# A change to a kernel

A Trainium2 kernel in raw Bass. Each change is traced through the code before it is run; then its result is given, and at the end why.

## The inputs

From the reference program:

~~~python
kernel_name = 'mk_flamingo_gated_d1_seqx_r4_893e5c'
~~~

The reference program's inputs, by name, type and shape:

~~~text
x: float32 [4, 512, 512]
itok_BxS_13_99985: int32 [4, 512]
ctx_2048: float32 [4, 512, 512]
g_xattn: float32 [1]
g_ffn: float32 [1]
L0_ffn_gate_W: float32 [6, 512]
L0_ffn_W1: float32 [6, 512, 352]
L0_ffn_b1: float32 [6, 352]
L0_ffn_W2: float32 [6, 352, 512]
L0_ffn_b2: float32 [6, 512]
~~~

## The kernel

This version passes the check below. Parts that the changes do not touch are left out, as marked.

~~~python
from contextlib import ExitStack
import math
import concourse.bass as bass
from concourse import mybir
FP32 = mybir.dt.float32
FP32R = mybir.dt.float32r
BF16 = mybir.dt.bfloat16
FP16 = mybir.dt.float16
I32 = mybir.dt.int32
U32 = mybir.dt.uint32
ALU = mybir.AluOpType
ACT = mybir.ActivationFunctionType
AX_X = mybir.AxisListType.X
P = 128
# ... lines 15 to 23 left out
class Chain:
# ... lines 25 to 30 left out
    def wait(self, count, apart=False):
        if apart:
            wait_apart(self.engine, self.sem, count, self.counted)
        else:
            self.engine.wait_ge(self.sem, count)
    def run(self, ins, apart=False):
        self.wait(self.sign(ins), apart)
def flamingo_kernel(nc, x, ids, ctx, g_xattn, g_ffn, gate_w, w1, b1, w2, b2, out):
    B, S, D = x.shape
    E = ctx.shape[0]
    F1 = ctx.shape[1]
    NE, _, F2 = w1.shape
    N = B * S
    KD = D // P
    DS = D + 2
    KF1 = F1 // P
    IDC = N // P
# ... lines 48 to 54 stand in the diff
    AHEAD = 4
    TT = S // P
    EARLY = TT + E - 1
    PREP = TILES - 7
    LATER = TILES - E
    BY_ACT = (0, 1)
    BY_DVE = tuple(n for n in range(E * KD) if n not in BY_ACT)
    FC = -(-F2 // P)
    MA = F2 - (FC - 1) * P
# ... lines 64 to 69 stand in the diff
    PARTS = [slice(0, KD * P), slice(KD * P, W1N), slice(W1N, WN)]
    EXPERT_IDS = VOCAB // E
    assert N <= 2048 and AHEAD == E and E + 1 == RING - 1
    assert EARLY < RING + 2 and TILES - 7 > EARLY + 2 and F1 == D and MA % 32 == 0 and FC == 3 and 2 * LW == P and B >= 2
    x_rows = x.rearrange("b s d -> (b s) d")
    x1_rows = nc.dram_tensor("x1_scratch", [N + TILES * P, DS], FP32, kind="Internal").ap()
    with ExitStack() as stack:
        def sb(name, shape, dt=FP32):
            return stack.enter_context(nc.sbuf_tensor(name, shape, dt))
        def sem(name):
            return stack.enter_context(nc.semaphore(name))
        banks = [stack.enter_context(nc.psum_tensor(f"bank{i}", [P, 512], FP32)) for i in range(8)]
        hT_ps, aT_ps, y_ps, z_ps = banks[0:4]
        t_ps, hid_ps, o_ps = banks[0:2], (z_ps, y_ps), banks[4:8]
        weights = (nc.sbuf_base + 31) // 32 * 32
        w_raw = [sb(f"w_raw{s}", [P, WN]) for s in range(2)]
        w_hi = [sb(f"w_hi{s}", [P, WN], FP32R) for s in range(2)]
        w_lo = [sb(f"w_lo{s}", [P, WN], FP32R) for s in range(2)]
        h = sb("h", [P, D])
# ... lines 89 to 93 left out
        ident = sb("ident", [P, P])
        neg_ident = sb("neg_ident", [P, P], FP32R)
        ones = sb("ones", [P, P])
        act_last = sb("act_last", [P, S])
        X1B = TT * DS
        CTX = E * KD * F1 * 4
        FIRST = [TT * D * 4, 2 * S * 4, KD * S * 4, KD * S * 4, X1B * 4]
# ... lines 101 to 106 left out
        raw_ctx = at("raw_ctx", [P, E, KF1, D], FP32, 2 * CTX)
        place = [2 * CTX + sum(FIRST[:i]) for i in range(len(FIRST))]
        h2 = at("h2", [P, TT * D], FP32, place[0])
        act = at("act", [P, 2, S], FP32, place[1])
        h2T_hi0 = at("h2T_hi0", [P, KD * S], FP32R, place[2])
        h2T_lo0 = at("h2T_lo0", [P, KD * S], FP32R, place[3])
        x1_even = at("x1_even", [P, X1B], FP32, place[4])
        w_lo1 = weights + 5 * WN * 4
# ... lines 115 to 125 left out
        def mix_bank(b):
            return t_ps[1] if b else o_ps[0]
        def rest_of(tensor, start, stop):
            return tensor[:, PARTS[1]].rearrange("p (k f) -> p k f", k=KD)[:, :, start:stop]
        def part_of(tensor, piece, s=0):
            if piece == 1:
                return rest_of(tensor, 0, P + LW if s else REST)
            if piece == 0:
                return tensor[:, PARTS[0]].rearrange("p (k f) -> p k f", k=KD)
            return tensor[:, PARTS[2]]
        def h2T_of(b, k):
            place = slice((b % 2) * (KD * S) + k * S, (b % 2) * (KD * S) + (k + 1) * S)
            if b == 0:
                place = slice(k * S, (k + 1) * S)
                return h2T_hi0[:, place], h2T_lo0[:, place]
            return ctx_hi[:, place], ctx_lo[:, place]
        gw_rows = nc.alloc_sbuf_tensor_at("gw_rows", [NE, D], FP32, offset=w_lo1 + 2 * KD * P * 4)
        b1_rows = nc.alloc_sbuf_tensor_at("b1_rows", [NE, 4 * P], FP32, offset=w_lo1 + 2 * KD * P * 4 + D * 4)
        tables = sb("tables", [P, TABLES * NE])
        gwT = tables[:, 0:KD * NE].rearrange("p (k e) -> p k e", e=NE)
        b2_rows = sb("b2_rows", [P, D])
# ... lines 147 to 153 left out
        def table(*shape):
            start = used[0]
            used[0] = start + math.prod(shape)
            assert used[0] <= WN - D
            flat = w_raw[0][:, start:used[0]]
# ... lines 159 to 167 left out
        ones_h = sb("ones_h", [P, P], BF16)
# ... lines 169 to 195 left out
        DIGITS = 2
        tile_hot = w_raw[0][:, 0:IDC * DIGITS * LATER // 2].bitcast(FP16).rearrange("p (c g j) -> p c g j", g=DIGITS, j=LATER)
        slot_hot = w_raw[1][:, 0:IDC * P // 2].bitcast(FP16).rearrange("p (c s) -> p c s", s=P)
        FIRST_AT = IDC * P // 2
        first_hot = w_raw[1][:, FIRST_AT:FIRST_AT + IDC * DIGITS * E // 2].bitcast(FP16).rearrange(
# ... lines 201 to 236 left out
        iota_made, ones_made, consts_made = sem("iota_made"), sem("ones_made"), sem("consts_made")
# ... lines 238 to 264 left out
        hi_done = [sem(f"hi_done{s}") for s in range(2)]
        lo_done = [sem(f"lo_done{s}") for s in range(2)]
        hid_done, gelu_done, a2_ready = sem("hid_done"), sem("gelu_done"), sem("a2_ready")
# ... lines 268 to 275 left out
        def b1_of(s, c, rows, e):
            place = (KD + s * FC + c) * NE
            return tables[rows, place:place + NE][:, bass.ds(e, 1)]
        primed = (o_taken, out_stored, gelu_done, a2_ready)
# ... lines 280 to 287 left out
        def _(sp):
# ... lines 289 to 299 left out
            def load_experts(b):
                wait_apart(sp, gate_ready, b + 1, waited)
                full = (FC - 1) * P
                chosen = [sp.value_load(top_idx[0:1, s:s + 1], min_val=0, max_val=NE - 1) for s in range(2)]
                one, two = chosen
                first, second = w_raw
# ... lines 306 to 309 left out
                def w2_blocks(e, start):
                    return w2[bass.ds(e, 1), start:start + full].rearrange("o (c p) d -> p (o c) d", p=P)
                last = slice(W1N + (FC - 1) * D, WN)
                blocks = [raw[:, W1N:W1N + (FC - 1) * D].rearrange("p (c d) -> p c d", d=D) for raw in w_raw]
                if b > 0:
                    sp.wait_ge(lo_done[0], len(PARTS) * b)
                sp.dma_start(part_of(first, 0), w1_cols(one, 0, P)).then_inc(w1_here[0], 16)
                sp.dma_start(rest_of(first, 0, P + MA), w1_cols(one, P, F2)).then_inc(w1_rest_here[0], 16)
                sp.dma_start(rest_of(first, P + MA, REST), w1_cols(two, 0, MB)).then_inc(w1_rest_here[0], 16)
                sp.dma_start(blocks[0], w2_blocks(one, 0)).then_inc(w2_here[0], 16)
                sp.dma_start(first[0:MA, last], w2_rows(one, full, F2)).then_inc(w2_here[0], 16)
                sp.dma_start(first[MA:P, last], w2_rows(two, 0, MB)).then_inc(w2_here[0], 16)
                if b > 0:
                    sp.wait_ge(lo_done[1], len(PARTS) * b)
                sp.dma_start(part_of(second, 0), w1_cols(two, MB, MB + P)).then_inc(w1_here[1], 16)
                sp.dma_start(rest_of(second, 0, P + LW), w1_cols(two, MB + P, F2)).then_inc(w1_rest_here[1], 16)
                sp.dma_start(blocks[1], w2_blocks(two, MB)).then_inc(w2_here[1], 16)
                for half in range(2):
                    sp.dma_start(second[half * LW:(half + 1) * LW, last], w2_rows(two, F2 - LW, F2)).then_inc(w2_here[1], 16)
                for e, rows in ((one, (64, 65, 96)), (two, (66, 67, 97))):
                    for row in rows:
                        sp.dma_start(b2_rows[row:row + 1, :], b2[bass.ds(e, 1), :]).then_inc(w2_here[1], 16)
            def store(b):
                for t in range(TT):
                    wait_apart(sp, o_taken, TT * b + t + 2, waited)
                    sp.dma_start(out.rearrange("b s d -> (b s) d")[bass.ds(b * S + t * P, P), :],
                                 x1_of(b, t * DS, D)).then_inc(out_stored, 16)
# ... lines 337 to 341 left out
            load_experts(0)
            sp.wait_ge(tiles_landed, TILES)
            for b in range(0, B - 1):
                wait_apart(sp, h2_ready, TT * b + TT, waited)
                wait_apart(sp, out_stored, 16 * TT * b + 1, waited)
                load_x1(b + 1)
                load_experts(b + 1)
                store(b)
            store(B - 1)
            wait_primed(sp, out_stored, 16 * TT * B)
        @block.gpsimd
        def _(pool):
# ... lines 354 to 361 stand in the diff
            chain = Chain(pool, pool_step, waited)
            chain.at = 1
            pool.memset(b1_rows[:, 0:MA], 0.0).then_inc(b1_padded, 1)
            pool.memset(b1_rows[:, MA + F2:4 * P], 0.0).then_inc(b1_padded, 1)
            pool.memset(b2_rows[:, :], 0.0).then_inc(pads_made, 1)
            pool.wait_ge(part_made, 1)
            for column, row in ((0, 64), (2, 65), (1, 66), (3, 67)):
                pool.tensor_scalar(bias_mask[:, column:column + 1], part[:, 0:1], float(row), None, ALU.is_equal).then_inc(masks_made, 1)
            for column in range(2):
                pool.tensor_scalar(bias_mix[:, column:column + 1], part[:, 0:1], float(96 + column), None, ALU.is_equal).then_inc(masks_made, 1)
            pool.wait_ge(masks_made, 6)
            pool.tensor_tensor(bias_mask[:, 0:2], bias_mask[:, 0:2], bias_mix[:, 0:2], ALU.add).then_inc(masks_made, 1)
# ... lines 374 to 376 left out
            def gather(j, r):
                pool.indirect_dma_start(x_ring[:, r * DS:r * DS + D], None, x_rows,
# ... lines 379 to 398 left out
            def by_expert(values):
                return values.unsqueeze(2).to_broadcast([P, E, IDC])
            pool.wait_ge(ext_made, 1)
            run(pool.tensor_tensor(own_tile[:, :], rank[:, :], pslot[:, :], ALU.subtract))
# ... lines 403 to 405 left out
            run(pool.tensor_tensor(starts[:, :], ends[:, :], ntile[:, :], ALU.subtract))
            run(pool.tensor_tensor(shift[:, :], starts[:, E:2 * E], ends[:, 0:E], ALU.subtract))
# ... lines 408 to 426 left out
                    pool.wait_ge(scattered[r - 1], 16 * k + 16)
                    pool.sem_inc(tiles_landed, 1)
                    gather(j + RING - 1, r - 1)
            for j in range(LOOPED + 1, TILES):
                scatter(j, j % RING)
                landed(j - 1)
                if j + RING - 1 < TILES:
                    gather(j + RING - 1, (j - 1) % RING)
                if j + AHEAD < TILES:
                    inverse_root(j + AHEAD)
            landed(TILES - 1)
        @block.vector
# ... lines 439 to 444 stand in the diff
            dve.wait_ge(part_made, 1)
            dve.tensor_scalar(ident[:, :], col[:, :], part[:, 0:1], None, ALU.is_equal).then_inc(consts_made, 1)
            dve.tensor_scalar(below[:, :], col[:, :], part[:, 0:1], None, ALU.is_gt).then_inc(consts_made, 1)
            dve.tensor_scalar(neg_ident[:, :], col[:, :], part[:, 0:1], -1.0, ALU.is_equal, ALU.mult).then_inc(consts_made, 1)
            dve.wait_ge(ones_made, 2)
            dve.tensor_scalar(early[:, :], ones[:, :], part[:, 0:1], float(S // IDC), ALU.mult, ALU.is_lt).then_inc(consts_made, 1)
            dve.tensor_copy(col_h[:, :], col[:, :]).then_inc(tables_made, 1)
            dve.memset(eps_row[:, 0:1], 0.0).then_inc(tables_made, 1)
            dve.memset(eps_row[:, 1:2], EPS).then_inc(tables_made, 1)
            dve.tensor_copy(slot[:, :], slot_i[:, :]).then_inc(tables_made, 1)
            dve.memset(least[:, 0, :], 1.0).then_inc(tables_made, 1)
            dve.memset(least[:, E, :], 0.0).then_inc(tables_made, 1)
# ... lines 457 to 464 left out
            run(dve.tensor_tensor(member[:, :, :], least[:, 0:E, :], least[:, 1:E + 1, :], ALU.subtract))
# ... lines 466 to 468 left out
            run(dve.tensor_tensor_scan(scan0[:, 1:1 + E * IDC], ones[:, 0:E * IDC], flat, 0.0, ALU.mult, ALU.add))
# ... lines 470 to 473 left out
            def by_expert(values):
                return values.unsqueeze(2).to_broadcast([P, E, IDC])
            ranked = chain.sign(dve.scalar_tensor_tensor(base[:, :], prefix, -1.0, scan0[:, 0:E * IDC:IDC], ALU.add, ALU.subtract))
# ... lines 477 to 495 left out
            firsts = chain.sign(dve.scalar_tensor_tensor(first_hot[:, :, 1, :], rank[:, :].unsqueeze(2).to_broadcast([P, IDC, E]), float(P),
# ... lines 497 to 501 left out
            dve.tensor_tensor(first_hot[:, :, 0, :], first_hot[:, :, 1, :], token_h[:, :].unsqueeze(2).to_broadcast([P, IDC, E]),
                              ALU.mult).then_inc(first_hot_done, 1)
            chain.wait(tiles)
            run(dve.tensor_tensor(ntile[:, E:2 * E], ntile[:, E:2 * E], ntile[:, 0:E], ALU.subtract))
            dve.tensor_tensor_scan(ends[:, :], ones[:, 0:2 * E], ntile[:, :], float(E), ALU.mult, ALU.add).then_inc(ext_made, 1)
            def rows_of(place, bank, size, signal):
                run(dve.scalar_tensor_tensor(unused[:, place], bank[:, size:2 * size], 1.0, slot[:, place], ALU.subtract, ALU.mult))
                run(dve.tensor_tensor(rows_f[:, place], bank[:, 0:size], unused[:, place], ALU.subtract))
                dve.tensor_scalar(get_rows[:, place], rows_f[:, place], float(N - 1), None, ALU.min).then_inc(signal, 1)
                dve.tensor_copy(put_rows[:, place], rows_f[:, place]).then_inc(signal, 1)
            dve.wait_ge(first_rows_done, 1)
            rows_of(slice(0, E), aT_ps, E, first_routed)
            def ring_row(j, start, size):
                return x_ring[:, bass.ds((j % RING) * DS + start, size)]
            def rows_statistics(j):
                dve.wait_ge(gathered[j % RING], 16 * (j // RING) + 16)
                run(dve.bn_stats(stats1[:, :], ring_row(j, 0, D)), apart=True)
                run(dve.bn_aggr(mv1[:, :], stats1[:, :]))
                dve.tensor_scalar(ve1[:, :], mv1[:, 1:2], EPS, None, ALU.add).then_inc(ve_ready, 1)
            def residual(j, bank=y_ps):
                dve.wait_ge(y_done, j + 1)
                place = ring_row(j, 0, D)
                dve.scalar_tensor_tensor(place, bank[:, :], tg[:, 0:1], place, ALU.mult, ALU.add).then_inc(y_taken, 1)
                wait_apart(dve, y_taken, j + 1, waited)
                run(dve.bn_stats(stats2[:, :], ring_row(j, 0, D)), apart=True)
                run(dve.bn_aggr(mv2[:, :], stats2[:, :]))
                dve.tensor_tensor(ring_row(j, D, 2), mv2[:, :], eps_row[:, :], ALU.add).then_inc(x1_ready, 1)
            def normalise(j):
                dve.wait_ge(rstd_ready, j + 1)
                at_least(dve, hT_done, j)
                dve.tensor_scalar(h[:, :], ring_row(j, 0, D), mv1[:, 0:1], rstd1[:, :],
                                  ALU.subtract, ALU.mult).then_inc(h_ready, 1)
            def h_low(j):
                dve.wait_ge(hT_hi_done, j + 1)
                hi, lo = hT_of(j)
                dve.tensor_tensor(lo[:, :, :].rearrange("p k t -> p (k t)"), hT_bank(j)[:, :],
                                  hi[:, :, :].rearrange("p k t -> p (k t)").bitcast(FP32),
                                  ALU.subtract).then_inc(hT_lo_done, 1)
            def a_low(j, bank=aT_ps, hi=aT_hi, lo=aT_lo):
                dve.wait_ge(aT_hi_done, j + 1)
                dve.tensor_tensor(lo[:, :, :].rearrange("p k t -> p (k t)"), bank[:, :],
                                  hi[:, :, :].rearrange("p k t -> p (k t)").bitcast(FP32),
                                  ALU.subtract).then_inc(aT_lo_done, 1)
# ... lines 545 to 547 left out
            def ctx_low(n):
                dve.wait_ge(ctx_hi_done, n + 1)
                dve.tensor_tensor(ctx_lo[:, n * F1:(n + 1) * F1], o_ps[n % 4][:, :],
                                  ctx_hi[:, n * F1:(n + 1) * F1].bitcast(FP32), ALU.subtract).then_inc(ctx_lo_done, 1)
# ... lines 552 to 570 left out
            tiled = chain.sign(dve.tensor_tensor(ones_part, col_h[:, E:TILES].unsqueeze(1).to_broadcast([P, IDC, LATER]),
                                                 ptile[:, :].unsqueeze(2).to_broadcast([P, IDC, LATER]), ALU.is_equal))
            dve.wait_ge(ext_made, 1)
            ended_by = chain.sign(dve.tensor_tensor(ended[:, :, :], col[:, E:TILES].unsqueeze(2).to_broadcast([P, LATER, 2 * E]),
                                                    ends[:, :].unsqueeze(1).to_broadcast([P, LATER, 2 * E]), ALU.is_ge))
            chain.wait(tiled)
            dve.tensor_tensor(tile_hot[:, :, 0, :], ones_part, token_h[:, :].unsqueeze(2).to_broadcast([P, IDC, LATER]),
# ... lines 578 to 591 left out
            rows_of(slice(E, TILES), o_ps[0], LATER, routed)
            ctx_low(15)
            for j in range(2, PREP):
# ... lines 595 to 601 left out
            def ffn_normalise(b, ts=range(TT)):
                at_least(dve, h2T_done, KD * b)
                for t in ts:
                    dve.wait_ge(x1_here[t], 16 * b + 16)
                    dve.tensor_scalar(h2[:, t * D:(t + 1) * D], x1_of(b, t * DS, D), x1_of(b, t * DS + D, 1),
                                      x1_of(b, t * DS + D + 1, 1), ALU.subtract, ALU.mult).then_inc(h2_ready, 1)
            def ffn_h_low(b, banks, ks=range(KD)):
                for k in ks:
                    dve.wait_ge(h2T_hi_done, KD * b + k + 1)
                    hi, lo = h2T_of(b, k)
                    dve.tensor_tensor(lo, banks[k % len(banks)][:, :], hi.bitcast(FP32),
                                      ALU.subtract).then_inc(h2T_lo_done, 1)
            def scale_logits(b):
                dve.wait_ge(logit_done, b + 1)
                run(dve.tensor_scalar(logit[:, :], t_ps[0][0:1, 0:NE], 1.0 / S, None, ALU.mult))
                dve.tensor_reduce(neg_max[:, :], logit[:, :], AX_X, ALU.max, negate=True).then_inc(neg_max_ready, 1)
            def choose(b):
                dve.wait_ge(expo_done, b + 1)
                run(dve.reciprocal(einv[:, :], esum[:, :]))
# ... lines 621 to 626 stand in the diff
                run(dve.tensor_copy(mix1[:, 2:4].bitcast(FP32R), mix1[:, 0:2]))
                dve.tensor_tensor(mix1[:, 4:6], mix1[:, 0:2], mix1[:, 2:4], ALU.subtract).then_inc(mix1_ready, 1)
            def spread_mix(b):
                dve.wait_ge(mix_spread, b + 1)
                spread, at = mix_bank(b), (b % 2) * 3
                dve.tensor_copy(mix[:, at:at + 2], spread[:, 0:2])
                dve.tensor_copy(mix[0:MA, at + 2:at + 3], spread[0:MA, 0:1])
                dve.tensor_copy(mix[MA:P, at + 2:at + 3], spread[MA:P, 1:2])
                run(dve.tensor_tensor(bias_mix[LW:P, :], spread[LW:P, 2:6], bias_mask[LW:P, :], ALU.mult))
                dve.tensor_reduce(bias_of[LW:P, b % 2:b % 2 + 1], bias_mix[LW:P, :], AX_X, ALU.add).then_inc(mix_ready, 1)
            def split_low(b, s, piece):
                dve.wait_ge(hi_done[s], len(PARTS) * b + piece + 1)
                raw, hi, lo = w_raw[s], w_hi[s], w_lo[s]
                if s == 0 or piece == 0:
                    dve.tensor_tensor(part_of(lo, piece), part_of(raw, piece), part_of(hi, piece).bitcast(FP32),
                                      ALU.subtract).then_inc(lo_done[s], 1)
                elif piece == 1:
                    dve.tensor_tensor(rest_of(hi, P + LW, REST), rest_of(raw, P, P + LW), rest_of(hi, P, P + LW).bitcast(FP32),
                                      ALU.subtract)
# ... lines 646 to 666 stand in the diff
                run(dve.tensor_scalar(a2_hi[0:LW, c, :], src, w, None, ALU.mult))
                dve.tensor_scalar(a2_lo[0:LW, c, :], src, w, None, ALU.mult)
# ... lines 669 to 675 stand in the diff
                    dve.wait_ge(mix_ready, b + 1)
                src = act[:, c % 2, :] if c < FC - 1 else act_last[:, :]
                column = (b % 2) * 3 + (s if c < FC - 1 else 2)
                w = mix[:, column:column + 1]
                run(dve.tensor_scalar(a2_hi[:, c, :], src, w, None, ALU.mult))
                dve.scalar_tensor_tensor(a2_lo[:, c, :], src, w, a2_hi[:, c, :].bitcast(FP32),
                                         ALU.mult, ALU.subtract).then_inc(a2_ready, 1)
            def finish(b):
                for t in range(TT):
                    dve.wait_ge(o_done, TT * b + t + 1)
                    place = x1_of(b, t * DS, D)
                    dve.tensor_tensor(place, o_ps[t][:, :], place, ALU.add).then_inc(o_taken, 1)
            for j in range(PREP, TILES):
                if j == PREP + 5:
                    dve.wait_ge(masks_made, 7)
                    spread_mix(0)
                if j == PREP + 3:
                    scale_logits(0)
                a_low(j - 1)
# ... lines 695 to 700 stand in the diff
                if j + 2 < TILES:
                    rows_statistics(j + 2)
                if j < PREP + 2:
                    half_of_batch = TT // 2 * (j - PREP)
                    ffn_normalise(0, range(half_of_batch, half_of_batch + TT // 2))
                if j == PREP + 3:
                    choose(0)
                if PREP + 3 <= j:
                    ffn_h_low(0, o_ps, [j - PREP - 3])
                if j == PREP + 5:
                    split_low(0, 0, 0)
                    split_low(0, 0, 1)
                if j == TILES - 1:
                    split_low(0, 0, 2)
            a_low(TILES - 1, hT_ps, hT_hi, hT_lo)
# ... lines 716 to 737 stand in the diff
                        split_low(b + 1, 0, piece)
                finish(b)
            for b in range(0, B - 1):
                batch(b, True)
            batch(B - 1, False)
        @block.scalar
        def _(sc):
            sc.dma_start(gates_in[:, 0:1], g_xattn.rearrange("(o n) -> o n", o=1)).then_inc(gates_here, 16)
            sc.dma_start(gates_in[:, 1:2], g_ffn.rearrange("(o n) -> o n", o=1)).then_inc(gates_here, 16)
            sc.dma_start(gw_rows[:, :], gate_w).then_inc(gw_here, 16)
            sc.dma_start(b1_rows[:, MA:MA + F2], b1).then_inc(gw_here, 16)
            def h_high(j):
# ... lines 750 to 762 left out
            def ctx_high(n):
                sc.wait_ge(ctxT_done, n + 1)
                sc.activation(ctx_hi[:, n * F1:(n + 1) * F1], o_ps[n % 4][:, :], ACT.Copy).then_inc(ctx_hi_done, 1)
            def ctx_low_alone(n):
                sc.wait_ge(ctx_rest_done, BY_ACT.index(n) + 1)
                sc.activation(ctx_lo[:, n * F1:(n + 1) * F1], o_ps[n % 4][:, :], ACT.Copy).then_inc(ctx_lo_by_act, 1)
# ... lines 769 to 792 left out
            for j in range(2, PREP):
# ... lines 794 to 799 left out
                    sc.activation(h2T_of(b, k)[0], banks[k % len(banks)][:, :],
                                  ACT.Identity, accum_out=hsum[:, k:k + 1]).then_inc(h2T_hi_done, 1)
            def exponents(b):
                sc.wait_ge(neg_max_ready, b + 1)
                sc.activation(expo[:, :], logit[:, :], ACT.Exp, bias=neg_max[:, 0:1],
                              accum_out=esum[:, 0:1]).then_inc(expo_done, 1)
            def split_high(b, s, piece):
                here, each = ((w1_here[s], 16), (w1_rest_here[s], 16 * W1_REST_DMAS[s]), (w2_here[s], 16 * W2_DMAS[s]))[piece]
                sc.wait_ge(here, each * (b + 1))
                if b > 0:
                    wait_pair(sc, b - 1, s)
                if s == 1 and piece == 2:
# ... lines 812 to 818 stand in the diff
                    sc.activation(act[:, c % 2, :], hid_ps[k % 2][:, :], ACT.Gelu,
                                  bias=b1_of(s, c, slice(0, P), chosen[s])).then_inc(gelu_done, 1)
                elif s == 0:
                    sc.wait_ge(hid_done, 2 * FC * b + k + 1)
                    sc.activation(act_last[0:MA, :], hid_ps[k % 2][0:MA, :], ACT.Gelu, bias=b1_of(0, c, slice(0, MA), chosen[0]))
                    sc.activation(act_last[MA:P, :], hid_ps[k % 2][MA:P, :], ACT.Gelu,
                                  bias=b1_of(1, FC, slice(MA, P), chosen[1])).then_inc(gelu_done, 1)
                else:
                    sc.wait_ge(hid_done, 2 * FC * b + k + 1)
                    wait_primed(sc, a2_ready, (2 * b + 1) * FC + 1)
                    sc.activation(act[0:LW, 0, :], hid_ps[k % 2][LW:P, :], ACT.Copy).then_inc(half_copied, 1)
                    sc.wait_ge(folded, b + 1)
                    sc.activation(act_last[0:LW, :], act[0:LW, 0, :], ACT.Gelu,
                                  bias=b1_of(1, c, slice(0, LW), chosen[1])).then_inc(gelu_done, 1)
            for j in range(PREP, TILES):
# ... lines 834 to 839 left out
                if j == PREP + 2:
                    ffn_h_high(0, o_ps)
                if j == PREP + 3:
                    exponents(0)
                    bring_tables(ACT.Silu)
                if j == PREP + 5:
# ... lines 846 to 850 left out
            def batch(b, more):
                bring_tables(ACT.Gelu)
                wait_apart(sc, gate_ready, b + 1, waited)
                chosen = [sc.value_load(top_idx[0:1, s:s + 1], min_val=0, max_val=NE - 1) for s in range(2)]
                gelu_of(b, 0, 0, chosen)
                split_high(b, 1, 0)
                split_high(b, 1, 1)
                gelu_of(b, 0, 1, chosen)
                split_high(b, 1, 2)
                for c in range(2, FC):
                    gelu_of(b, 0, c, chosen)
                if more:
                    ffn_h_high(b + 1, t_ps)
# ... lines 864 to 870 stand in the diff
                        split_high(b + 1, 0, piece)
            for b in range(0, B - 1):
                batch(b, True)
            batch(B - 1, False)
        @block.tensor
        def _(pe):
# ... lines 877 to 884 stand in the diff
            pe.matmul(hT_ps[:, 0:E], below[:, :], rowcnt[:, :], start=True, stop=True)
            pe.matmul(hT_ps[:, E:2 * E], early[:, :], rowcnt[:, :], start=True, stop=True)
            pe.matmul(hT_ps[:, 2 * E:3 * E], ones_h[:, :], rowcnt[:, :], start=True, stop=True).then_inc(counts_done, 1)
            def spread_gates():
                pe.wait_ge(gates_here, 32)
                pe.matmul(z_ps[:, 0:2], ones[0:1, :], gates_in[0:1, :], start=True, stop=True).then_inc(tanh_in, 1)
            def turn_small_tables():
                pe.wait_ge(gw_here, 32)
                for k in range(KD):
                    pe.transpose(y_ps[:, k * NE:(k + 1) * NE], gw_rows[:, k * P:(k + 1) * P], ident[0:NE, 0:NE])
                pe.wait_ge(b1_padded, 2)
                starts = [MA, MA + P, MA + 2 * P, MA + MB, MA + MB + P, MA + MB + 2 * P, 0]
                for c, start in enumerate(starts):
                    last = pe.transpose(y_ps[:, (KD + c) * NE:(KD + c + 1) * NE], b1_rows[:, start:start + P], ident[0:NE, 0:NE])
                last.then_inc(gwT_done, 1)
            def invert(bank, slots, tiles, size):
                for c in range(IDC):
                    last = pe.matmul(bank[:, 0:DIGITS * size], slots[:, c, :],
                                     tiles[:, c].rearrange("p g j -> p (g j)"), start=(c == 0), stop=(c == IDC - 1))
                return last
            def split_product(dst, stationary, moving, first, last):
# ... lines 906 to 909 left out
                return pe.matmul(dst, s_lo, m_hi, start=False, stop=last)
            def transpose_h(j):
                pe.wait_ge(h_ready, j + 1)
                at_least(pe, hT_lo_done, j if j > 1 else 0)
                for k in range(KD):
                    last = pe.transpose(hT_bank(j)[:, k * P:(k + 1) * P], h[:, k * P:(k + 1) * P], ident[:, :])
                last.then_inc(hT_done, 1)
            def transpose_a(j, bank=aT_ps):
# ... lines 918 to 921 left out
                for k in range(KF1):
                    last = pe.transpose(bank[:, k * P:(k + 1) * P], a[:, k * P:(k + 1) * P], ident[:, :])
                last.then_inc(aT_done, 1)
            def expert_of(j):
                return j if j < E else pe.value_load(te_i[0:1, bass.ds(j - E, 1)], min_val=0, max_val=E - 1)
            def expert_product(e, dst, src_hi, src_lo, lo_done, count, first_wait=None, middle=None, between=None):
                def product(k, src, weights, first, last):
                    return pe.matmul(dst[:, :], src[:, k, :], weights[:, bass.ds(e * (KD * F1) + k * F1, F1)],
                                     start=first, stop=last)
# ... lines 931 to 938 left out
                pe.wait_ge(lo_done, count)
                for k in range(KD):
                    if between and k == KD - 1:
                        between()
                    last = product(k, src_lo, ctx_hi, False, k == KD - 1)
                return last
# ... lines 945 to 948 left out
            def first_product(j, e, middle=None):
# ... lines 950 to 956 left out
                hi, lo = hT_of(j)
                expert_product(e, z_bank(j), hi, lo, hT_lo_done, j + 1, low_context if j < E else None,
# ... lines 959 to 963 left out
            def transpose_ctx(n):
# ... lines 965 to 968 left out
                    pe.wait_ge(ctx_lo_by_act, by_act_until(n - 3))
                elif n >= 4:
                    pe.wait_ge(ctx_lo_done, by_dve_until(n - 3))
                for m in range(KF1):
                    last = pe.transpose(o_ps[n % 4][:, m * P:(m + 1) * P], raw_ctx[:, e, m, k * P:(k + 1) * P], ident[:, :])
                last.then_inc(ctxT_done, 1)
            def rest_of_ctx(n):
                pe.wait_ge(ctx_hi_done, n + 1)
                e, k = divmod(n, KD)
                for m in range(KF1):
                    pe.matmul(o_ps[n % 4][:, m * P:(m + 1) * P], raw_ctx[:, e, m, k * P:(k + 1) * P],
                              ident[:, :], is_transpose=True, start=(m == 0), stop=False)
                pe.matmul(o_ps[n % 4][:, :], neg_ident[:, :], ctx_hi[:, n * F1:(n + 1) * F1],
                          start=False, stop=True).then_inc(ctx_rest_done, 1)
            spread_gates()
            warm_up(WARM[1])
            transpose_ctx(0)
            transpose_ctx(1)
            transpose_ctx(2)
            rest_of_ctx(0)
            pe.wait_ge(slot_hot_done, IDC)
            pe.wait_ge(first_hot_done, 1)
            invert(aT_ps, slot_hot, first_hot, E).then_inc(first_rows_done, 1)
            transpose_ctx(3)
            rest_of_ctx(1)
            for n in range(4, 8):
                transpose_ctx(n)
            turn_small_tables()
            for n in range(8, 12):
                transpose_ctx(n)
            transpose_h(0)
# ... lines 1000 to 1010 left out
            invert(o_ps[0], slot_hot, tile_hot, LATER).then_inc(rows_done, 1)
# ... lines 1012 to 1019 left out
            for j in range(2, PREP):
                tile_step(j)
            def transpose_h2(b, ks):
                pe.wait_ge(h2_ready, TT * b + TT)
                for k in ks:
# ... lines 1025 to 1027 left out
                    for t in range(TT):
                        last = pe.transpose(t_ps[k % 2][:, t * P:(t + 1) * P],
                                            h2[:, t * D + k * P:t * D + (k + 1) * P], ident[:, :])
                    last.then_inc(h2T_done, 1)
            def transpose_first_h2():
                pe.wait_ge(h2_ready, TT)
                for k in range(KD):
                    for t in range(TT):
                        last = pe.transpose(o_ps[k][:, t * P:(t + 1) * P],
                                            h2[:, t * D + k * P:t * D + (k + 1) * P], ident[:, :])
                    last.then_inc(h2T_done, 1)
            def logits(b):
                if isinstance(b, int) and b == 0:
                    pe.wait_ge(h2T_hi_done, KD)
                    pe.wait_ge(hT_lo_done, PREP + 4)
                else:
                    pe.wait_ge(h2T_hi_done, KD * b + KD)
                    pe.wait_ge(h2T_lo_done, KD * b + KD - 1)
                for k in range(KD):
                    last = pe.matmul(t_ps[0][0:1, 0:NE], hsum[:, k:k + 1], gwT[:, k, :], start=(k == 0), stop=(k == KD - 1))
                last.then_inc(logit_done, 1)
            def spread_mix(b):
# ... lines 1050 to 1061 stand in the diff
                    if k < KD - 1:
                        pe.matmul(bank[:, :], both, h_hi, start=(k == 0), stop=False)
                    last = pe.matmul(bank[0:LW, :], high, h_lo, start=False, stop=False)
                    if k == KD - 1:
                        last = pe.matmul(bank[:, :], both, h_hi, start=False, stop=True)
                    return last
# ... lines 1068 to 1087 stand in the diff
                    for c in cs:
                        place = slice(W1N + c * D, W1N + (c + 1) * D)
# ... lines 1090 to 1100 stand in the diff
            for j in range(PREP, TILES):
                transpose_a(j - 1)
                if j == PREP + 3:
                    logits(0)
                first_product(j, e)
                if j == PREP + 3:
                    pe.wait_ge(neg_max_ready, 1)
                if j + 1 < TILES:
                    transpose_h(j + 1)
                    if j == PREP + 2:
                        transpose_first_h2()
                    second_product(j - 1, e_before)
                    e_before, e = e, expert_of(j + 1)
                else:
                    second_product(j - 1, e_before, lambda: transpose_a(TILES - 1, hT_ps))
                if j == PREP + 4:
# ... lines 1117 to 1122 left out
            pe.wait_ge(y_taken, TILES - 1)
            full = list(range(FC - 1))
            def batch(b, more):
                hidden(b, 0)
                output(b, 0, full)
                if more and b > 0:
                    transpose_h2(b + 1, (0, 1))
                output(b, 0, [FC - 1], range(0, TT // 2))
                if more:
                    transpose_h2(b + 1, (2, 3) if b > 0 else (0, 1))
                output(b, 0, [FC - 1], range(TT // 2, TT)).then_inc(pair_done, 1)
                if more and b > 0:
                    logits(b + 1)
# ... lines 1136 to 1143 stand in the diff
_INS = ["x", "itok_BxS_13_99985", "ctx_2048", "g_xattn", "g_ffn", "L0_ffn_gate_W", "L0_ffn_W1", "L0_ffn_b1",
        "L0_ffn_W2", "L0_ffn_b2"]
def kernel(**inputs):
    import numpy as _np
    import concourse.bacc as _bacc
    from concourse import mybir as _mybir
    from concourse.bass_utils import run_bass_kernel_spmd as _run
    nc = _bacc.Bacc("TRN2", target_bir_lowering=False, num_devices=1)
    arrays, args = {}, []
    for name in _INS:
        a = _np.ascontiguousarray(inputs[name])
        arrays[f"in_{name}"] = a
        args.append(nc.dram_tensor(f"in_{name}", a.shape, _mybir.dt.from_np(a.dtype), kind="ExternalInput").ap())
# ... lines 1157 to 1161 left out
~~~

## The check

Each version is built for the chip and then run in the instruction-level simulator with its race detector on. The run must end, and the outputs must be finite and agree with the reference within bounds. A version can fail by a data race, a semaphore race, a deadlock, NaN or inf, wrong values, a read of memory that it has not written, or a refusal by the build. The simulator fills memory that was never written with NaN and refuses most reads of bytes that still belong to an earlier tile. The race detector takes semaphore waits and drains, with what follows from them, as order. Queue order serves between TensorE's matmuls and transposes, except in the row-tile case below; on another engine it does not order a compute instruction's write after an earlier compute instruction's read, whatever the distance. It also counts as data races, when nothing orders them, two engines on one PSUM bank and 32-partition quadrant, reads included; two matmuls from different row tiles of one tiling mode into one bank and quadrant; and two Pool instructions in which different Q7 cores both read or both write the same 16 partitions, the cores being counted from each operand's start partition. A wait on an engine's compute instruction covers its earlier compute instructions. Most reads of SBUF or PSUM bytes last written under another tensor's name are refused, padding included.

## Change 1, to the kernel above

~~~diff
--- before.py
+++ after.py
@@ -48,7 +48,7 @@
     FIRST_BY_POOL = 3
     FAR = 1024.0
     AFTER_ROWS = E - 1
-    WARM = (10, 10)
+    WARM = (7, 10)
     TILES = N // P + E - 1
     RING = 6
     LOOPED = (TILES - RING + 1) // RING * RING
@@ -64,6 +64,7 @@
     MB = P - MA
     LW = F2 - MB - (FC - 1) * P
     TABLES = KD + 2 * FC + 1
+    ORDER = (tuple(range(FC)), (0, FC - 1, 1))
     REST = (FC - 1) * P
     W1N = KD * P + KD * REST
     WN = W1N + FC * D
@@ -354,8 +355,6 @@
             pool.iota(col_i[:, :], [[1, P]], base=0, channel_multiplier=0).then_inc(iota_made, 1)
             pool.iota(part_i[:, :], [[0, 1]], base=0, channel_multiplier=1).then_inc(iota_made, 1)
             pool.iota(slot_i[:, :], [[P, TILES]], base=N, channel_multiplier=1).then_inc(iota_made, 1)
-            pool.memset(ones[:, :], 1.0).then_inc(ones_made, 1)
-            pool.memset(ones_h[:, :], 1.0).then_inc(ones_made, 1)
             pool.iota(token_i[:, :], [[1, IDC]], base=0, channel_multiplier=IDC).then_inc(token_made, 1)
             pool.memset(half[:, :], -0.5).then_inc(pool_step, 1)
             pool.wait_ge(pool_step, 1)
@@ -439,6 +438,8 @@
         def _(dve):
             chain = Chain(dve, dve_step, waited)
             run = chain.run
+            dve.memset(ones_h[:, :], 1.0).then_inc(ones_made, 1)
+            dve.memset(ones[:, :], 1.0).then_inc(ones_made, 1)
             dve.wait_ge(iota_made, 3)
             dve.tensor_copy(part[:, :], part_i[:, :]).then_inc(part_made, 1)
             run(dve.tensor_copy(col[:, :], col_i[:, :]))
@@ -621,6 +622,7 @@
                 run(dve.tensor_scalar(prob[:, 0:NE], expo[:, :], einv[:, 0:1], None, ALU.mult), apart=True)
                 run(dve.max(top[:, :], prob[:, :]), apart=True)
                 dve.max_index(top_idx[:, :], top[:, :], prob[:, :]).then_inc(gate_ready, 1)
+            def mixing(b):
                 run(dve.tensor_tensor(tsum[:, :], top[:, 0:1], top[:, 1:2], ALU.add))
                 run(dve.reciprocal(tinv[:, :], tsum[:, :]))
                 run(dve.tensor_scalar(mix1[:, 0:2], top[:, 0:2], tinv[:, 0:1], tg[0:1, 1:2], ALU.mult, ALU.mult))
@@ -646,21 +648,24 @@
                     dve.tensor_tensor(rest_of(lo, 0, P), rest_of(raw, 0, P), rest_of(hi, 0, P).bitcast(FP32),
                                       ALU.subtract).then_inc(lo_done[s], 1)
                 else:
-                    last = slice(WN - D, WN)
-                    dve.tensor_tensor(lo[MA:P, last], b2_rows[MA:P, :], lo[MA:P, last].bitcast(FP32), ALU.subtract)
-                    dve.tensor_tensor(lo[0:LW, last], raw[0:LW, last], hi[0:LW, last].bitcast(FP32), ALU.subtract)
                     dve.tensor_tensor(lo[:, W1N:WN - D], raw[:, W1N:WN - D], hi[:, W1N:WN - D].bitcast(FP32),
                                       ALU.subtract).then_inc(lo_done[s], 1)
+            def split_low_last(b):
+                dve.wait_ge(hi_done[1], len(PARTS) * (b + 1))
+                raw, hi, lo = w_raw[1], w_hi[1], w_lo[1]
+                last = slice(WN - D, WN)
+                dve.tensor_tensor(lo[MA:P, last], b2_rows[MA:P, :], lo[MA:P, last].bitcast(FP32), ALU.subtract)
+                dve.tensor_tensor(lo[0:LW, last], raw[0:LW, last], hi[0:LW, last].bitcast(FP32), ALU.subtract)
             def fold(b):
                 dve.wait_ge(half_copied, b + 1)
-                bank = hid_ps[(2 * FC - 1) % 2]
+                bank = hid_ps[(FC + ORDER[1].index(FC - 1)) % 2]
                 dve.tensor_tensor(act[0:LW, 0, :], bank[0:LW, :], act[0:LW, 0, :], ALU.add).then_inc(folded, 1)
             def fill_bias(b):
                 dve.tensor_scalar(a2_lo[LW:P, FC - 1, :].rearrange("p (t s) -> p t s", s=P),
                                   ones[LW:P, :].unsqueeze(1).to_broadcast([P - LW, TT, P]),
                                   bias_of[LW:P, b % 2:b % 2 + 1], None, ALU.mult)
             def weigh_last(b):
-                dve.wait_ge(gelu_done, (2 * b + 2) * FC + 1)
+                dve.wait_ge(gelu_done, (2 * b + 1) * FC + ORDER[1].index(FC - 1) + 2)
                 w = mix[0:LW, (b % 2) * 3 + 1:(b % 2) * 3 + 2]
                 src = act_last[0:LW, :]
                 c = FC - 1
@@ -669,7 +674,7 @@
                 dve.scalar_tensor_tensor(a2_hi[LW:P, c, :], src, w, a2_hi[0:LW, c, :].bitcast(FP32),
                                          ALU.mult, ALU.subtract).then_inc(a2_ready, 1)
             def weigh(b, s, c):
-                dve.wait_ge(gelu_done, (2 * b + s) * FC + c + 2)
+                dve.wait_ge(gelu_done, (2 * b + s) * FC + ORDER[s].index(c) + 2)
                 if 2 * b + s > 0:
                     wait_pair(dve, *divmod(2 * b + s - 1, 2))
                 if s == 0 and c == 0:
@@ -695,6 +700,8 @@
                 if j + 1 < TILES:
                     normalise(j + 1)
                 residual(j - 2)
+                if j == PREP + 4:
+                    mixing(0)
                 if j + 1 < TILES:
                     h_low(j + 1)
                 up(j)
@@ -716,22 +723,25 @@
             residual(TILES - 2)
             residual(TILES - 1, aT_ps)
             def batch(b, more):
-                for c in range(FC):
-                    weigh(b, 0, c)
-                    if c < 2:
-                        split_low(b, 1, c)
+                weigh(b, 0, 0)
+                weigh(b, 0, 1)
+                split_low(b, 1, 0)
+                split_low(b, 1, 1)
+                weigh(b, 0, 2)
                 if more:
                     ffn_normalise(b + 1)
-                split_low(b, 1, 2)
+                split_low_last(b)
                 if more:
                     ffn_h_low(b + 1, t_ps)
                     scale_logits(b + 1)
                     choose(b + 1)
-                for c in range(FC - 1):
-                    weigh(b, 1, c)
+                    mixing(b + 1)
+                split_low(b, 1, 2)
+                weigh(b, 1, 0)
                 fill_bias(b)
                 fold(b)
                 weigh_last(b)
+                weigh(b, 1, 1)
                 if more:
                     spread_mix(b + 1)
                     for piece in range(len(PARTS)):
@@ -812,7 +822,7 @@
                     sc.activation(w_lo[1][LW:P, WN - D:WN], b2_rows[LW:P, :], ACT.Copy)
                 sc.activation(part_of(w_hi[s], piece, s), part_of(w_raw[s], piece, s), ACT.Copy).then_inc(hi_done[s], 1)
             def gelu_of(b, s, c, chosen):
-                k = s * FC + c
+                k = s * FC + ORDER[s].index(c)
                 wait_primed(sc, a2_ready, 2 * FC * b + max(k - FC + 1, 0))
                 if c < FC - 1:
                     sc.wait_ge(hid_done, 2 * FC * b + k + 1)
@@ -864,7 +874,7 @@
                     bring_tables(ACT.Exp)
                     exponents(b + 1)
                     bring_tables(ACT.Gelu)
-                for c in range(FC):
+                for c in ORDER[1]:
                     gelu_of(b, 1, c, chosen)
                 if more:
                     for piece in range(len(PARTS)):
@@ -877,8 +887,9 @@
             def warm_up(count):
                 for _ in range(count):
                     pe.transpose(o_ps[3][:, 0:P], ident[:, :], ident[:, :])
-            pe.wait_ge(consts_made, 1)
-            warm_up(WARM[0])
+            pe.wait_ge(ones_made, 1)
+            for _ in range(WARM[0]):
+                pe.matmul(o_ps[3][:, :], ones_h[:, :], ones_h[:, :].unsqueeze(1).to_broadcast([P, 4, P]), start=True, stop=True)
             pe.wait_ge(consts_made, 4)
             pe.wait_ge(ones_made, 2)
             pe.wait_ge(rowcnt_done, 1)
@@ -1050,12 +1061,12 @@
                 pe.wait_ge(mix1_ready, b + 1)
                 pe.matmul(mix_bank(b)[:, 0:6], ones[0:1, :], mix1[:, :], start=True, stop=True).then_inc(mix_spread, 1)
             def hidden_block(b, s, c, k):
-                if c < 2 and k == 0:
-                    pe.wait_ge(lo_done[s], len(PARTS) * b + c + 1)
+                if k == 0:
+                    pe.wait_ge(lo_done[s], len(PARTS) * b + min(c, 1) + 1)
                 if c == 0:
                     pe.wait_ge(h2T_lo_done, KD * b + k + 1)
                 col0 = k * P if c == 0 else KD * P + k * REST + (c - 1) * P
-                bank = hid_ps[(s * FC + c) % 2]
+                bank = hid_ps[(s * FC + ORDER[s].index(c)) % 2]
                 if s == 1 and c == FC - 1:
                     h_hi, h_lo = h2T_of(b, k)
                     both, high = w_hi[1][:, col0:col0 + P], w_hi[1][:, col0:col0 + LW]
@@ -1068,20 +1079,20 @@
                 return split_product(bank[:, :], (w_hi[s][:, col0:col0 + P], w_lo[s][:, col0:col0 + P]),
                                      h2T_of(b, k), k == 0, k == KD - 1)
             def hidden(b, s, more=False):
-                for c in range(FC):
-                    k6 = s * FC + c
+                for n, c in enumerate(ORDER[s]):
+                    k6 = s * FC + n
                     wait_primed(pe, gelu_done, 2 * FC * b + max(k6 - 1, 0))
                     for k in range(1 if b == 0 and k6 == 0 else 0, KD):
                         last = hidden_block(b, s, c, k)
                     last.then_inc(hid_done, 1)
-                    if more and b == 0 and c == 0:
+                    if more and b == 0 and n == 0:
                         logits(b + 1)
-                    if more and c == (1 if b == 0 else 0):
+                    if more and n == (1 if b == 0 else 0):
                         spread_mix(b + 1)
             def output(b, s, cs, ts=range(TT)):
                 pe.wait_ge(lo_done[s], len(PARTS) * (b + 1))
                 for c in cs:
-                    pe.wait_ge(a2_ready, (2 * b + s) * FC + c + 2)
+                    pe.wait_ge(a2_ready, (2 * b + s) * FC + ORDER[s].index(c) + 2)
                 if s == 0 and cs[0] == 0:
                     wait_primed(pe, o_taken, TT * b)
                 for t in ts:
@@ -1090,11 +1101,11 @@
                         a2 = (a2_hi[:, c, t * P:(t + 1) * P], a2_lo[:, c, t * P:(t + 1) * P])
                         if s == 1 and c == FC - 1:
                             pe.matmul(o_ps[t][:, :], a2[0], w_hi[1][:, place], start=False, stop=False)
-                            last = pe.matmul(o_ps[t][:, :], a2[1], w_lo[1][:, place], start=False, stop=True)
+                            last = pe.matmul(o_ps[t][:, :], a2[1], w_lo[1][:, place], start=False, stop=False)
                         else:
                             last = split_product(o_ps[t][:, :], a2, (w_hi[s][:, place], w_lo[s][:, place]),
-                                                 s == 0 and c == 0, False)
-                    if s == 1 and cs[-1] == FC - 1:
+                                                 s == 0 and c == 0, s == 1 and c == ORDER[1][-1])
+                    if s == 1 and cs[-1] == ORDER[1][-1]:
                         last.then_inc(o_done, 1)
                 return last
             e_before, e = expert_of(PREP - 1), expert_of(PREP)
@@ -1136,8 +1147,8 @@
                 elif more:
                     transpose_h2(b + 1, (2, 3))
                 hidden(b, 1, more)
-                output(b, 1, full)
-                output(b, 1, [FC - 1])
+                for c in ORDER[1]:
+                    output(b, 1, [c])
             for b in range(0, B - 1):
                 batch(b, True)
             batch(B - 1, False)
~~~

### Trace

**1. The hunks, in order.**
- `WARM` (10,10)→(7,10).
- New `ORDER = ((0,1,2),(0,2,1))`.
- Pool loses its memsets of `ones` and `ones_h`; DVE gains both, `ones_h` first, each raising `ones_made`.
- `choose` is cut at `gate_ready`; the tail becomes `mixing`.
- `split_low` loses the last-block operations, which become `split_low_last` with no increment.
- `fold`, `weigh_last` and `weigh` take positions from `ORDER`.
- `mixing(0)` goes at `PREP + 4`.
- The DVE `batch` is reordered.
- `gelu_of` and the ACT loop use `ORDER`.
- PE warm-up becomes bf16 matmuls into `o_ps[3]`.
- `hidden_block`, `hidden` and `output` use `ORDER`; stop and `o_done` move to c=1.

**2. `ones` and `ones_h`.** PE waits `ones_made` ≥ 1 and reads `ones_h`. Could the first increment belong to `ones`? Both come from DVE, `ones_h` first, and a wait on an engine's compute instruction covers its earlier compute instructions, so value 1 means `ones_h`. PE's later `wait_ge(ones_made, 2)` precedes every use of `ones` and of the counts matmuls. DVE's own readers follow `dve.wait_ge(ones_made, 2)`. Printed Pool code reads neither. Left-out Pool and ACT lines cannot be judged.

**3. Warm-up.** Out is `o_ps[3][:, :]`, 512 fp32, one bank. Stationary is [128,128] bf16, moving [128,4,128] with a zero step, 512 columns, which meets the Trainium skill's PSUM limit of 512 fp32 output columns per matmul. Nobody reads `o_ps[3]` before `transpose_ctx(3)`, on the same PE queue. The removed `consts_made` ≥ 1 wait guarded `ident`; the following `consts_made` ≥ 4 still precedes its first use. The 3-D moving operand against a 2-D output has equal element counts; whether the builder objects is not shown.

**4. `mixing(0)`.** Can DVE wait for PE while PE waits for DVE? DVE at j=PREP+4: `a_low(PREP+3)`, `normalise(PREP+5)`, `residual(PREP+2)`, which needs `y_done` PREP+3 from PE's iteration PREP+3. Then `mixing(0)`, which waits only on its own chain. DVE's `spread_mix(0)` comes at PREP+5. PE's first spread call lies in left-out lines, apparently under `if j == PREP + 4`; there it follows `second_product(PREP+3)`, which needs `a_low(PREP+3)`, already past. That closes for this placement.
Data: `top` is written by a `run` in `choose(0)`, and nothing printed overwrites it before `mixing`. `mix1` is rewritten for b+1 only after DVE's `spread_mix(b)` saw `mix_spread`, so PE's read is over.

**5. `split_low_last`.** It waits `hi_done[1]` ≥ 3(b+1), the same value as piece 2 before. ACT writes `w_lo[1][LW:P, WN-D:WN]` before that third increment, so `lo[MA:P, last]` is written under its own name. From LW=64, MA=96 and F2=352. Input pairs start at 96/96 and 0/0, the same quadrant.
Does anyone see `lo_done[1]`=3(b+1) before the last block? `split_low(b,1,2)` is later on DVE and its increment covers the earlier operations. PE `output` waits for that value, and sp waits for `3*b` before overwriting raw and `b2_rows`. Old w_lo readers: ACT's `wait_pair(sc, b - 1, s)` precedes `hi_done`.

**6. Later piece 2: deadlock?** It now follows `choose(b+1)` and `mixing(b+1)`. `scale_logits(b+1)` needs PE `logits(b+1)`. At b=0 that sits after n=0 of `hidden(0,1)`, which needs `lo_done[1]` ≥ 1; at n=1, c=2 needs min(2,1)+1=2. DVE ran pieces 0 and 1 before. PE then waits `mix1_ready` 2, raised before DVE's piece 2. For b>0 the logits come before `hidden(b,1)`. Only `output(b,1)` and sp's next load wait for piece 2, and sp's `gate_ready` b+2 comes from `choose(b+1)`, earlier still. There is no cycle.
The earlier swap, weigh(0,1) before split 0 and 1, needs gelu 1. ACT does split_high(1,0), (1,1) and then that gelu, without needing `lo_done[1]` of this batch.

**7. Positions and banks for s=1.** k=3 is c=0 in `hid_ps[1]`, k=4 is c=2 in `hid_ps[0]`, k=5 is c=1 in `hid_ps[1]`. `fold` uses (3+1)%2=0, the c=2 bank. PE at k=4 requires three gelus (k=2 done, old user of bank 0); at k=5 four gelus (k=3 done). Next batch's k=0 and k=1 require all six. The c=2 gelu increments only after `half_copied` and `folded`, so both readers of bank 0 have finished.
c=2 of w1 reads columns P..2P of the rest, both halves produced under piece 1; `lo_done[1]` ≥ 3b+2 covers them.

**8. `act` and `act_last`.** k=3 writes `act[:,0]` after 6b+1 weighs, so weigh(0,0) has read it. k=4 borrows `act[0:LW,0]`: `wait_primed(sc, a2_ready, (2*b+1)*FC+1)` asks 6b+4 weighs, i.e. three of s=0 plus weigh(1,0). DVE now runs weigh(1,0) before `fold`, so no wait hangs. `act_last` was read by weigh(0,2), the third. k=5 writes `act[:,1]` after 6b+3, past weigh(0,1).
ACT's own read of `act[0:LW,0]` against its write at next k=0: that write waits 6(b+1) weighs, including `weigh_last`, which waited for that gelu. The write-after-read is ordered by semaphores.

**9. Weigh counts.** With the primed one: weigh(1,0) waits 6b+5, `weigh_last` 6b+6, weigh(1,1) 6b+7, which are gelus 4, 5 and 6. PE waits the same numbers on `a2_ready`, produced in the order 0, last, 1. `fill_bias` writes `a2_lo[LW:P,2]` after weigh(1,0), whose `wait_pair` for (b,0) frees the buffer; `weigh_last`'s increment publishes it. Its `bias_of` input is ordered by the `mix_ready` wait in weigh(b,0,0).

**10. Output group.** s=0, c=0 starts. For s=1 the calls are [0], [2], [1]: c=0 passes False, c=2 has stop=False, c=1 passes stop=True. `o_done` fires only for s=1, cs[-1]=1, once per t: TT per batch. s=0 with full=[0,1] is excluded by `s == 1`. `finish` thus sees complete sums, and the last `o_done` comes after every read of `w_hi[1]`, `w_lo[1]` and a2, as buffer reuse needs.

**11. `mix` and other write-after-reads on DVE.** `spread_mix(b+1)` writes the other parity from batch b's weighs; batch b−1's readers are covered by many chain waits in between. `t_ps[1]` for b+1≥1 is written by PE after `mix1_ready`, after DVE's low halves were taken from it.

**12. Weighing.** No fault was found. The riskiest new access is PE's early read of `ones_h`, closed by `dve.memset(ones_h...)` being the first `ones_made` increment; next comes the borrowed `act[0:LW,0]`, closed by the 6b+4 wait. What remains is unseen lines and the builder's view of the broadcast moving operand. The forecast is a pass.

Verdict before the run: it passes the check (chance of passing: 87 in 100).

### Result

The version passed the check. It also gave the right result on a Trainium2 chip.

## Why change 1 passed

A near version failed with a semaphore race:

~~~text
SemaphoreRace: PE (I-2387) waits for semaphore $108 ones_made >= 1, which can be met by DVE (I-751) (incremented it to 1) and also by Pool (I-450) (incremented it to 2): on hardware the wait may pass after either.
~~~

From that version to this one:

~~~diff
--- before.py
+++ after.py
@@ -49,5 +49,5 @@
     FAR = 1024.0
     AFTER_ROWS = E - 1
-    WARM = (14, 10)
+    WARM = (7, 10)
     TILES = N // P + E - 1
     RING = 6
@@ -356,5 +356,4 @@
             pool.iota(part_i[:, :], [[0, 1]], base=0, channel_multiplier=1).then_inc(iota_made, 1)
             pool.iota(slot_i[:, :], [[P, TILES]], base=N, channel_multiplier=1).then_inc(iota_made, 1)
-            pool.memset(ones_h[:, :], 1.0).then_inc(ones_made, 1)
             pool.iota(token_i[:, :], [[1, IDC]], base=0, channel_multiplier=IDC).then_inc(token_made, 1)
             pool.memset(half[:, :], -0.5).then_inc(pool_step, 1)
@@ -440,4 +439,5 @@
             chain = Chain(dve, dve_step, waited)
             run = chain.run
+            dve.memset(ones_h[:, :], 1.0).then_inc(ones_made, 1)
             dve.memset(ones[:, :], 1.0).then_inc(ones_made, 1)
             dve.wait_ge(iota_made, 3)
@@ -885,9 +885,10 @@
         @block.tensor
         def _(pe):
-            def warm_up(count, square):
+            def warm_up(count):
                 for _ in range(count):
-                    pe.transpose(o_ps[3][:, 0:P], square[:, :], square[:, :])
+                    pe.transpose(o_ps[3][:, 0:P], ident[:, :], ident[:, :])
             pe.wait_ge(ones_made, 1)
-            warm_up(WARM[0], ones)
+            for _ in range(WARM[0]):
+                pe.matmul(o_ps[3][:, :], ones_h[:, :], ones_h[:, :].unsqueeze(1).to_broadcast([P, 4, P]), start=True, stop=True)
             pe.wait_ge(consts_made, 4)
             pe.wait_ge(ones_made, 2)
@@ -992,5 +993,5 @@
                           start=False, stop=True).then_inc(ctx_rest_done, 1)
             spread_gates()
-            warm_up(WARM[1], ident)
+            warm_up(WARM[1])
             transpose_ctx(0)
             transpose_ctx(1)
~~~

The easiest place to break is the new early read of `ones_h` by PE behind `pe.wait_ge(ones_made, 1)`. A count of 1 names one memset only if every other increment of `ones_made` is ordered after that memset's increment or after the wait. Here DVE makes both increments, `dve.memset(ones_h[:, :], 1.0)` first and `ones` second, so value 1 means that `ones_h` is written. `ones` itself is read by PE only after `pe.wait_ge(ones_made, 2)`.

The near version kept `pool.memset(ones_h[:, :], 1.0).then_inc(ones_made, 1)` on Pool and the `ones` memset on DVE, while PE warmed up on `ones` behind the same wait for 1. Its message names exactly those: DVE (I-751) and Pool (I-450) can each meet PE's wait (I-2387). Were Pool first, the wait would pass without proof that `ones` was written. The rule, from the message, is that a wait that counts one increment must not be one that either of two producers' increments can meet, with the uncounted one ordered neither after the counted one nor after the wait. Moving the Pool memset to DVE ahead of the other removes the second producer, and PE now reads the buffer that comes first.

In the old kernel both memsets stood on Pool and the printed waits asked for 2.

The reordered second expert holds because its banks, counts and stop flag all follow `ORDER`; the borrowed `act[0:LW, 0, :]` is kept by the wait for `(2 * b + 1) * FC + 1`.

The trace in hindsight. Step 2 decided it: both `ones_made` increments come from DVE, with `ones_h` first, and the near version's race lies at that same wait. Steps 7 to 10 recount correctly: banks 1, 0, 1 for k = 3, 4, 5; waits 6b+5, 6b+6, 6b+7; stop and `o_done` at c = 1.

The result settles step 3's doubt for this build: the broadcast moving operand `[P, 4, P]` into a 512-column output is accepted, and ran on the chip. Step 4 rested on a left-out PE line for the place of `spread_mix(0)`; the pass shows only that its actual place does not hang. Step 2 also left unseen readers of `ones` and `ones_h` open, and no race was reported there.

To carry over. When a set-up write moves to another engine and a consumer begins to wait for a partial count, check that every increment of that semaphore that the count leaves out is ordered after the counted ones or after the wait, as it is when all are made by compute instructions of one engine in the order the count assumes, and that the consumer reads the buffer named by the counted ones.
